# A change to a kernel

A Trainium2 kernel in Tile for eight cores. Each change is traced through the code before it is run; then its result is given, and at the end why.

## The inputs

From the reference program:

~~~python
kernel_name = 'mk_adaln_ffn_d1_seqx_r4_d3d012'
_drawn_inputs = setup_float32
def setup_float32(seed: int=0):
    np.random.seed(seed)
    _w = jnp.asarray
    def _rec_inputs():
        import jax
        import jax.numpy as jnp
        _rk = jax.random.key(0)
        x = -1.394e-06 + 0.9999 * jax.random.normal(jax.random.fold_in(_rk, 1), (4, 512, 512), jnp.float32)
        _lenS = 512 - jax.random.randint(jax.random.fold_in(_rk, 7), (4,), 0, max(1, 512 // 4) + 1, jnp.int32)
        _lenS2 = 512 - jax.random.randint(jax.random.fold_in(_rk, 8), (4,), 0, max(1, 512 // 4) + 1, jnp.int32)
        cond_2048 = -0.00499425 + 1.0058 * jax.random.normal(jax.random.fold_in(_rk, 11), (4, 512), jnp.float32)
        return (x, cond_2048)
    x, cond_2048 = _rec_inputs()
    def _L0_cond_setup():
        import jax, jax.numpy as jnp
        import numpy as np
        B, T, D = (16, 128, 512)
        key = jax.random.key(0)
        k0, k1, k2, k3 = jax.random.split(key, 4)
        scale = 1.0 / np.sqrt(D)
        return {'initial_state': jax.random.normal(k0, (B, D), jnp.float32), 'inputs': jax.random.normal(k1, (B, T, D), jnp.float32), 'W_ih': jax.random.normal(k2, (D, 3 * D), jnp.float32) * scale, 'W_hh': jax.random.normal(k3, (D, 3 * D), jnp.float32) * scale, 'b_ih': jnp.zeros((3 * D,), jnp.float32), 'b_hh': jnp.zeros((3 * D,), jnp.float32)}
    _L0_cond_all = _L0_cond_setup()
    _L0_cond_in = {k: v for k, v in _L0_cond_all.items() if k in ('W_ih', 'W_hh', 'b_ih', 'b_hh')}
    del _L0_cond_all
    def _L0_ffn_setup():
        import jax, jax.numpy as jnp
        import numpy as np
        B, T, D, E, H = (4, 512, 512, 4, 2048)
        TOPK = 2
        CAPACITY_FACTOR = 1
        key = jax.random.key(0)
        k0, k1, k2, k3 = jax.random.split(key, 4)
        x = jax.random.normal(k0, (B, T, D), dtype=jnp.float32)
        Wg = jax.random.normal(k1, (D, E), dtype=jnp.float32) * 0.02
        bg = jnp.zeros((E,), dtype=jnp.float32)
        W1 = jax.random.normal(k2, (E, D, H), dtype=jnp.float32) * (1.0 / np.sqrt(D))
        W2 = jax.random.normal(k3, (E, H, D), dtype=jnp.float32) * (1.0 / np.sqrt(H))
        return {'x': x, 'Wg': Wg, 'bg': bg, 'W1': W1, 'W2': W2}
    _L0_ffn_all = _L0_ffn_setup()
    _L0_ffn_in = {k: v for k, v in _L0_ffn_all.items() if k in ('Wg', 'bg', 'W1', 'W2')}
    del _L0_ffn_all
    return {'x': x, 'cond_2048': cond_2048, 'L0_cond_W_ih': _L0_cond_in['W_ih'], 'L0_cond_W_hh': _L0_cond_in['W_hh'], 'L0_cond_b_ih': _L0_cond_in['b_ih'], 'L0_cond_b_hh': _L0_cond_in['b_hh'], 'L0_ffn_Wg': _L0_ffn_in['Wg'], 'L0_ffn_bg': _L0_ffn_in['bg'], 'L0_ffn_W1': _L0_ffn_in['W1'], 'L0_ffn_W2': _L0_ffn_in['W2']}
def setup_float32(seed=0):
    import zlib
    import numpy as np
    out = dict(_drawn_inputs(seed))
    spreads = {'L0_cond_b_ih': (0.0, 0.1), 'L0_cond_b_hh': (0.0, 0.1), 'L0_ffn_bg': (0.0, 0.1)}
    factors = {'cond_2048': 3.948}
    for name, (base, spread) in spreads.items():
        noise = np.random.default_rng([zlib.crc32(name.encode()), seed]).standard_normal(out[name].shape)
        drawn = base * np.exp(spread * noise) if base else spread * noise
        out[name] = jnp.asarray(drawn.astype(out[name].dtype))
    for name, factor in factors.items():
        out[name] = (out[name] * factor).astype(out[name].dtype)
    return out
def setup_inputs():
    return {k: jnp.asarray(v).astype(jnp.bfloat16) for k, v in setup_float32(0).items()}
~~~

## The kernel

This version passes the check below.

~~~python
from contextlib import ExitStack
from concourse import mybir, bass
import concourse.tile as tile
from concourse.replica_groups import get_cc_xor_peer_info
BF = mybir.dt.bfloat16
F32 = mybir.dt.float32
AF = mybir.ActivationFunctionType
OP = mybir.AluOpType
AX = mybir.AxisListType
ALL = [list(range(8))]
L = 8
C = 64 // L
W = 16
M = 3
LEAD = W + M
NT = 88
NQ = NT // L
NCOL = 4 * C
E = 4
PIECES = ((0, 256), (256, 256))
NQP = len(PIECES)
CAP = 112
TOL = 2.0 ** -6
NEG = -1.0e30
PE_ORDER = "gr0 gr1 gn0 gt0 gz0 gn1 s0A s1A gz1 r0A r1A s0B n0A r0B s1B n1A n0B r1B z0A z0B n1B z1B i0 z1A gt1 i1"
SPLIT = "0A 0B 1A"
PE_FIRST = "gr1 gt0 gt1 gn1 r1A r1B n1A n1B gz0 z0A z0B gr0 r0A r0B gn0 n0A n0B gz1 z1A z1B i0 i1"
ACT_ORDER = "R0 R1 Z0 T0 Z1 T1"
DVE_ORDER = "m0 m1 y0 q0 y1 h0 q1 h1"
POOL_ORDER = "b0 b1 f1 c0 c1 f0"
NEEDS = {"R0": "r0A r0B s0A s0B", "R1": "r1A r1B s1A s1B", "Z0": "z0A z0B", "Z1": "z1A z1B", "T0": "i0", "T1": "i1",
         "b0": "Z0", "b1": "Z1", "m0": "R0 n0A n0B", "m1": "R1 n1A n1B", "i0": "m0 gt0", "i1": "m1 gt1", "y0": "Z0", "y1": "Z1",
         "q0": "T0 Z0", "q1": "T1 Z1", "h0": "q0 y0", "h1": "q1 y1", "f0": "q0 y0", "f1": "q1 y1", "c0": "h0", "c1": "h1",
         "d0": "R0", "d1": "R1",
         **{"s" + u + h: "gr" + u for u in "01" for h in "AB"},
         **{p + u + h: "g" + p + u for p in "rnz" for u in "01" for h in "AB"}}
def order(emit, *lists):
    lists = [(i, l.split()) for i, l in enumerate(lists)]
    done = set()
    todo = {o for _, l in lists for o in l}
    while any(l for _, l in lists):
        for i, l in lists:
            if l and all(n in done or n not in todo for n in NEEDS.get(l[0], "").split()):
                o = l.pop(0)
                done.add(o)
                emit(o, i)
                break
        else:
            raise ValueError("the lists cannot be merged")
def input_shard_spec():
    return {}
def kernel(tc, ins, outs):
    nc = tc.nc
    out = outs[0]
    x, cond = ins["x"], ins["cond_2048"]
    w1d, w2d = ins["L0_ffn_W1"], ins["L0_ffn_W2"]
    pid = nc.sync.partition_id()
    with ExitStack() as es:
        cst = es.enter_context(tc.sbuf_pool(name="cst", bufs=1))
        gsb = ExitStack()
        gp = gsb.enter_context(tc.sbuf_pool(name="gp", bufs=1))
        asb = ExitStack()
        ap_ = asb.enter_context(tc.sbuf_pool(name="ap", bufs=1))
        wih = [ap_.tile([128, 4, 512], BF, name=f"wih{g}") for g in range(3)]
        whh = [gp.tile([128, 4, 512], BF, name=f"whh{g}") for g in range(3)]
        xtok = ap_.tile([NT, 4, 512], BF, name="xtok")
        ET = mybir.EngineType
        ms = ExitStack()
        ms.enter_context(tc.manual_schedule(engines={ET.Activation, ET.DVE, ET.PE, ET.Pool, ET.SP}))
        xres = cst.tile([128, 2, 512], BF, name="xres")
        xr = x.rearrange("b t d -> t b d")
        for arm in tc.SwitchCoreId([ET.SP]):
            t0 = arm.logical % 8 * 64 - LEAD
            lo, hi = max(-t0, 0), min(512 - t0, NT)
            for a_, b_ in ((lo, hi), (0, lo), (hi, NT)) if hi - lo < NT else ((0, 64), (64, NT)):
                if a_ < b_:
                    t = (t0 + a_) % 512
                    nc.sync.dma_start(out=xtok[a_:b_], in_=xr[t:t + b_ - a_])
        rows = ap_.tile([40, 128], BF, name="rows")
        nc.scalar.dma_start(out=rows[0:12], in_=ins["L0_cond_b_ih"].rearrange("(j p) -> j p", p=128))
        nc.scalar.dma_start(out=rows[12:24], in_=ins["L0_cond_b_hh"].rearrange("(j p) -> j p", p=128))
        nc.scalar.dma_start(out=rows[24:40], in_=cond.rearrange("b (k p) -> (b k) p", p=128))
        wg8 = cst.tile([128, 4, 8], BF, name="wg8")
        wg = wg8[:, :, 0:E]
        bg8 = cst.tile([1, 8], BF, name="bg8")
        nc.gpsimd.memset(wg8[:], 0.0)
        nc.gpsimd.memset(bg8[:], NEG)
        bg = cst.tile([128, E], BF, name="bg")
        for g in (1, 2, 0):
            nc.sync.dma_start(out=wih[g][:], in_=ins["L0_cond_W_ih"].rearrange("(k p) n -> p k n", p=128)[:, :, g * 512:(g + 1) * 512])
        for g in (0, 2, 1):
            nc.sync.dma_start(out=whh[g][:], in_=ins["L0_cond_W_hh"].rearrange("(k p) n -> p k n", p=128)[:, :, g * 512:(g + 1) * 512])
        nc.sync.dma_start(out=bg8[:, 0:E], in_=ins["L0_ffn_bg"][:].unsqueeze(0))
        nc.sync.dma_start(out=wg, in_=ins["L0_ffn_Wg"].rearrange("(k p) e -> p k e", p=128))
        nc.sync.dma_start(out=bg[:], in_=ins["L0_ffn_bg"][:].unsqueeze(0).broadcast_to([128, E]))
        w1 = [cst.tile([128, 4, 2048], BF, name=f"w1_{e}") for e in range(E)]
        w2 = [cst.tile([128, 16, 512], BF, name=f"w2_{e}") for e in range(E)]
        for b in range(4):
            nc.sync.dma_start(out=xres[b % 2 * 64:b % 2 * 64 + 64, b // 2, :], in_=x[b, bass.ds(pid * 64, 64), :])
        for e in range(E):
            nc.sync.dma_start(out=w1[e][:], in_=w1d[e].rearrange("(k p) h -> p k h", p=128))
            nc.sync.dma_start(out=w2[e][:], in_=w2d[e].rearrange("(c p) d -> p c d", p=128))
        ones = cst.tile([128, 128], F32, name="ones")
        oneb = cst.tile([128, 128], BF, name="oneb")
        ident = cst.tile([128, 128], BF, name="ident")
        nc.vector.memset(oneb[:], 1.0)
        nc.vector.memset(ones[:], 1.0)
        nc.gpsimd.affine_select(out=ident[:], in_=ones[:], pattern=[[-1, 128]], compare_op=OP.is_equal, fill=0.0, base=0, channel_multiplier=1)
        pm = cst.tile([128, 8], F32, name="pm")
        nc.vector.memset(pm[:], 0.0)
        nc.vector.memset(pm[:, 0:1], 1.0)
        pid_v = nc.vector.partition_id()
        is0 = cst.tile([128, 1], F32, name="is0")
        big = cst.tile([128, 1], F32, name="big")
        nc.vector.tensor_copy(is0[:], pm[:, bass.ds(pid_v, 1)])
        nc.vector.tensor_scalar(out=big[:], in0=is0[:], scalar1=1.0e30, scalar2=None, op0=OP.mult)
        froz = cst.tile([128, NT], F32, name="froz")
        nc.vector.memset(froz[:], 0.0)
        nc.vector.tensor_copy(froz[:, 0:LEAD], big[:].broadcast_to([128, LEAD]))
        iot = cst.tile([128, CAP], BF, name="iot")
        nc.gpsimd.iota(iot[:], pattern=[[1, CAP]], base=0, channel_multiplier=0, allow_small_or_imprecise_dtypes=True)
        rme = cst.tile([24, 8], F32, name="rme")
        nc.gpsimd.iota(rme[:], pattern=[[-1, 8]], base=0, channel_multiplier=1, allow_small_or_imprecise_dtypes=True)
        s24 = cst.tile([24, 8], F32, name="s24")
        s24b = cst.tile([24, 8], F32, name="s24b")
        sel24 = cst.tile([24, 8, 128], BF, name="sel24")
        nc.gpsimd.tensor_scalar(out=s24[:], in0=rme[:], scalar1=0.0, scalar2=None, op0=OP.is_equal)
        for v in (8.0, 16.0):
            nc.gpsimd.tensor_scalar(out=s24b[:], in0=rme[:], scalar1=v, scalar2=None, op0=OP.is_equal)
            nc.gpsimd.tensor_add(s24[:], s24[:], s24b[:])
        nc.gpsimd.tensor_copy(sel24[:], s24[:].unsqueeze(2).broadcast_to([24, 8, 128]))
        identf = cst.tile([128, 128], F32, name="identf")
        nc.gpsimd.affine_select(out=identf[:], in_=ones[:], pattern=[[-1, 128]], compare_op=OP.is_equal, fill=0.0, base=0, channel_multiplier=1)
        kp = cst.tile([128, 6, 2, E], BF, name="kp")
        H = cst.tile([128, 4, 4, C, L], BF, name="H")
        hW = cst.tile([128, 4, NCOL], F32, name="hW")
        hL = cst.tile([128, 4, NCOL], F32, name="hL")
        hb = [gp.tile([128, 2, NCOL], BF, name=f"hb0{u}") for u in range(2)]
        hf = [gp.tile([128, 2, NCOL], F32, name=f"hf0{u}") for u in range(2)]
        bib = cst.tile([128, 24], BF, name="bib")
        bi, bh = bib[:, 0:12], bib[:, 12:24]
        h0 = cst.tile([128, 4, 4], BF, name="h0")
        bsum = cst.tile([128, 12], F32, name="bsum")
        bhn = gp.tile([128, 4, NCOL], BF, name="bhn")
        xT = ap_.tile([128, 4, 4, NT], BF, name="xT")
        gi = [[gp.tile([128, L, 2, 4, NQ], BF, name=f"gi{g}{u}") for u in range(2)] for g in range(3)]
        for u in range(2):
            nc.vector.memset(hf[u][:], 0.0)
        nc.scalar.preload_act_table(AF.Sigmoid)
        psA = gsb.enter_context(tc.psum_pool(name="psA", bufs=1))
        GI_BANKS = ("z0", "z1", "n0")
        with tc.psum_pool(name="pp", bufs=4) as pp, tc.psum_pool(name="pr_", bufs=1) as prw:
            wm = psA.tile([128, 512], F32, name="pz0")[:, 0:128]
            def busy(n):
                for _ in range(n):
                    nc.tensor.matmul(wm, oneb[:], oneb[:], start=True, stop=True)
            busy(31)
            prt = prw.tile([128, 40], BF, name="prt")
            nc.tensor.transpose(prt[:], rows[:], ident[0:40, 0:40])
            for b in range(4):
                pt = pp.tile([128, 4, NT], BF, name="pt")
                for k in range(4):
                    nc.tensor.transpose(pt[:, k, :], xtok[:, b, k * 128:(k + 1) * 128], ident[0:NT, 0:NT])
                if b % 2 == 0:
                    nc.scalar.activation(xT[:, :, b, :], pt[:], AF.Copy)
                else:
                    nc.vector.tensor_copy(xT[:, :, b, :], pt[:])
            nc.vector.tensor_copy(bib[:], prt[:, 0:24])
            nc.vector.tensor_copy(h0[:], prt[:, 24:40].rearrange("p (b k) -> p k b", b=4))
            nc.vector.tensor_copy(bsum[:], bi)
            nc.vector.tensor_add(bsum[:, 0:8], bsum[:, 0:8], bh[:, 0:8])
            nc.vector.tensor_copy(bhn[:], bh[:, 8:12].unsqueeze(2).broadcast_to([128, 4, NCOL]))
            n0 = W // L + 1
            for u in range(2):
                nc.vector.tensor_scalar(out=hf[u][:].rearrange("p k (b i) -> p k b i", b=4)[:, :, :, 0:n0],
                                        in0=h0[:, 2 * u:2 * u + 2].unsqueeze(3).broadcast_to([128, 2, 4, n0]), scalar1=is0[:], scalar2=None, op0=OP.mult)
        gs = [gp.tile([128, 8, C, M], F32, name=f"gs{u}") for u in range(2)]
        gt = [gp.tile([128, 8, C, M], F32, name=f"gt{u}") for u in range(2)]
        g0 = [gp.tile([128, 8, C], F32, name=f"g0{u}") for u in range(2)]
        gz = gp.tile([128, 8, C, M], F32, name="gz")
        lead = lambda g, u: gi[g][u][:, 0:M].rearrange("p r j b q -> p (j b) q r")[:, :, 0:C]
        kbi = lambda v: v.rearrange("p k (b i) -> p (k b) i", b=4)
        for i, j in enumerate((4, 5, 6, 7, 8, 9, 10, 11, 2, 3, 0, 1)):
            g, jj = j // 4, j % 4
            u = jj // 2
            pg = psA.tile([128, 512], F32, name="p" + GI_BANKS[i % 3])[:, 0:4 * NT].rearrange("p (b q r) -> p b q r", b=4, q=NQ)
            for k in range(4):
                nc.tensor.matmul(pg.rearrange("p b q r -> p (b q r)"), wih[g][:, k, jj * 128:(jj + 1) * 128], xT[:, k].rearrange("p b t -> p (b t)"), start=(k == 0), stop=(k == 3))
            dst = gi[g][u][:, :, jj % 2].rearrange("p r b q -> p b q r")
            if g == 1:
                nc.vector.scalar_tensor_tensor(out=dst, in0=pg, scalar=bsum[:, j:j + 1], in1=froz[:].rearrange("p (q r) -> p q r", r=L).unsqueeze(1).broadcast_to([128, 4, NQ, L]), op0=OP.add, op1=OP.add)
            elif j in (9, 11, 0):
                nc.vector.tensor_scalar(out=dst, in0=pg, scalar1=bsum[:, j:j + 1], scalar2=None, op0=OP.add)
            else:
                nc.scalar.activation(dst, pg, AF.Identity, bias=bsum[:, j:j + 1])
            if g == 1 and j % 2:
                nc.scalar.activation(gs[u][:], lead(1, u), AF.Sigmoid)
                nc.gpsimd.tensor_mul(g0[u][:], gs[u][:, :, :, 0], kbi(hf[u][:]))
            if g == 2 and j % 2:
                eng = (nc.gpsimd, nc.vector)[u]
                nc.scalar.activation(gt[u][:], lead(2, u), AF.Tanh)
                if u:
                    eng.scalar_tensor_tensor(out=gt[u][:], in0=gs[u][:], scalar=1.0, in1=gt[u][:], op0=OP.subtract, op1=OP.mult)
                else:
                    eng.tensor_scalar(out=gz[:], in0=gs[u][:], scalar1=-1.0, scalar2=None, op0=OP.add)
                    eng.tensor_mul(gt[u][:], gz[:], gt[u][:])
                h = kbi(hf[u][:])
                for m in range(M):
                    if m:
                        eng.tensor_mul(g0[u][:], h, gs[u][:, :, :, m])
                    if m == M - 1:
                        eng.tensor_sub(kbi(hb[u][:]), g0[u][:], gt[u][:, :, :, m])
                    eng.tensor_sub(h, g0[u][:], gt[u][:, :, :, m])
        ms.close()
        asb.close()
        st = gsb.enter_context(tc.sbuf_pool(name="st", bufs=2))
        ps = gsb.enter_context(tc.psum_pool(name="ps", bufs=1))
        S = W + L
        v4 = lambda t: t.rearrange("p j (b i) -> p j b i", b=4)
        hs = [t[:] for t in hb]
        fs = [t[:] for t in hf]
        ms = ExitStack()
        ms.enter_context(tc.manual_schedule(engines={mybir.EngineType.Activation, mybir.EngineType.DVE, mybir.EngineType.PE, mybir.EngineType.Pool}))
        T = lambda n, dt: [st.tile([128, 2, NCOL], dt, name=f"{n}{u}")[:] for u in range(2)]
        for s in range(S):
            r_, q0 = (M + s) % L, (M + s) // L
            full = {n: (psA if n in GI_BANKS else ps).tile([128, 512], F32, name=f"p{n}") for n in [g + u for g in "rnzt" for u in "01"]}
            acc = {g: [full[g + u][:, 0:2 * NCOL].rearrange("p (k c) -> p k c", k=2) for u in "01"] for g in "rnzt"}
            rg, t1, nn, z, zh, q, hs2 = T("rg", F32), T("t1", BF), T("nn", F32), T("z", F32), T("zh", F32), T("q", BF), T("hb", BF)
            zb = T("zb", BF)
            if s == W - 1:
                fs2 = [hW[:, 2 * u:2 * u + 2] for u in range(2)]
            elif s == S - 1:
                fs2 = [hL[:, 2 * u:2 * u + 2] for u in range(2)]
            else:
                fs2 = T("hf", F32)
            hv = [H[:, 2 * u:2 * u + 2, :, :, s - W] for u in range(2)] if s >= W else None
            GI = {"r": 0, "z": 1, "t": 2}
            def emit(o, i):
                if o[0] == "d":
                    nc.tensor.matmul(full["r" + o[1]][:, 256:384], oneb[:], oneb[:], start=True, stop=True, skip_group_check=True)
                elif o[0] == "g":
                    g, u = o[1], int(o[2])
                    if g == "n":
                        nc.tensor.matmul(acc["n"][u], ident[:], bhn[:, 2 * u:2 * u + 2], start=True, stop=False, skip_group_check=True)
                    else:
                        nc.tensor.matmul(v4(acc[g][u]), ident[:], gi[GI[g]][u][:, r_, :, :, q0:q0 + C], start=True, stop=False, skip_group_check=True)
                elif o[0] in "rnzs":
                    u, kh = int(o[1]), "AB".index(o[2])
                    split = o[1:] in SPLIT.split() and s > 0 and o[0] in "rs"
                    if o[0] == "s" and not split:
                        return
                    src = (zbs if o[0] == "s" else qs if split else hs)[kh]
                    for j in (2 * u, 2 * u + 1):
                        for k in (2 * kh, 2 * kh + 1):
                            nc.tensor.matmul(acc["r" if o[0] == "s" else o[0]][u][:, j % 2, :], whh["rzn".index("r" if o[0] == "s" else o[0])][:, k, j * 128:(j + 1) * 128], src[:, k % 2, :],
                                             start=False, stop=(k == 3 and o[0] != "s"), skip_group_check=True)
                else:
                    u = int(o[1])
                    if o[0] == "i":
                        nc.tensor.matmul(acc["t"][u], ident[:], t1[u], start=False, stop=True, skip_group_check=True)
                    elif o[0] == "R":
                        nc.scalar.activation(rg[u], acc["r"][u], AF.Sigmoid)
                    elif o[0] == "Z":
                        nc.scalar.activation(z[u], acc["z"][u], AF.Sigmoid)
                    elif o[0] == "T":
                        nc.scalar.activation(nn[u], acc["t"][u], AF.Tanh, scale=-1.0)
                    elif o[0] == "m":
                        nc.vector.tensor_mul(t1[u], rg[u], acc["n"][u])
                    elif o[0] == "y":
                        (nc.vector, nc.gpsimd)[i - 2].tensor_mul(zh[u], z[u], fs[u])
                    elif o[0] == "f":
                        nc.gpsimd.tensor_add(fs2[u], zh[u], q[u])
                    elif o[0] == "b" and "AB"[u] in SPLIT and s < S - 1:
                        (nc.vector, nc.gpsimd)[i - 2].tensor_mul(zb[u], z[u], fs[u])
                    elif o[0] == "c" and W <= s < S - 1:
                        if i == 1:
                            nc.scalar.activation(hv[u], v4(hs2[u]), AF.Copy)
                        else:
                            nc.gpsimd.tensor_copy(hv[u], v4(hs2[u]))
                    elif o[0] == "q":
                        nc.vector.scalar_tensor_tensor(out=q[u], in0=z[u], scalar=1.0, in1=nn[u], op0=OP.subtract, op1=OP.mult)
                    elif o[0] == "h":
                        nc.vector.tensor_add(v4(hs2[u]) if s < S - 1 else hv[u], v4(zh[u]), v4(q[u]))
            order(emit, PE_ORDER if s else PE_FIRST, ACT_ORDER, DVE_ORDER, POOL_ORDER)
            hs, fs, zbs, qs = hs2, fs2, zb, q
        for _ in range(5):
            nc.tensor.matmul(full["r0"][:, 256:384], oneb[:], oneb[:], start=True, stop=True, skip_group_check=True)
        ms.close()
        gsb.close()
        fps = ExitStack()
        fp = fps.enter_context(tc.sbuf_pool(name="fp", bufs=1))
        ms = ExitStack()
        ms.enter_context(tc.manual_schedule(engines={ET.Activation, ET.DVE, ET.PE, ET.Pool, ET.SP}))
        bad = cst.tile([1, 1], mybir.dt.int32, name="bad")
        hL4 = hL[:].rearrange("p k (b i) -> p k b i", b=4)
        hW4 = hW[:].rearrange("p k (b i) -> p k b i", b=4)
        Hv = H[:].rearrange("p k b i s -> p k (b i s)")
        F = lambda n, sh, dt=F32: fp.tile(sh, dt, name=n)
        htok = [F(f"htok{g}", [128, 512], BF) for g in range(2)]
        key, dd, na, asg, prob, rs = (F(n, [128, 2, E]) for n in ("key", "dd", "na", "asg", "prob", "rs"))
        lrk = [[F(f"lrk{e}{g}", [128, 1]) for g in range(2)] for e in range(E)]
        pr2 = F("pr2", [128, 2, E])
        kT = F("kT", [24, 128], BF)
        mx = F("mx", [128, 2, 8])
        sm = F("sm", [128, 2])
        kS = F("kS", [1, E, 2, 128])
        S = [F(f"S{e}", [128, 2, CAP], BF) for e in range(E)]
        SpT = [F(f"SpT{e}", [CAP, 2, 128], BF) for e in range(E)]
        tokT = [[F(f"tokT{e}{u}", [128, 2, CAP], BF) for u in range(2)] for e in range(E)]
        h1 = [F(f"h1_{e}", [128, 16, CAP], BF) for e in range(E)]
        ks, wt, occ = (F(n, [CAP, E]) for n in ("ks", "wt", "occ"))
        nks = F("nks", [CAP, 1])
        cnt, w = ([F(f"{n}{e}", [CAP, 1]) for e in range(E)] for n in ("cnt", "w"))
        jl = F("jl", [128, 2, 128], BF)
        ev = F("ev", [128, 41])
        dj = F("dj", [128, 4, 4, C - 1])
        kbs = ExitStack()
        kbp = kbs.enter_context(tc.sbuf_pool(name="kbp", bufs=1))
        kB = [kbp.tile([CAP, 16, 128], F32, name=f"kB{e}") for e in range(E)]
        kD = nc.dram_tensor("kD", [8, 2 * E * 128], F32)
        pd = ExitStack()
        pda = pd.enter_context(tc.psum_pool(name="pda", bufs=1))
        pdb_ = ExitStack()
        pdb = pdb_.enter_context(tc.psum_pool(name="pdb", bufs=1))
        pl = pdb.tile([128, 2, 8], F32, name="pl")
        lg = pl[:, :, 0:E]
        ptg = [pda.tile([128, 2, CAP], F32, name=f"ptg{u}") for u in range(2)]
        def busy(n):
            for _ in range(n):
                nc.tensor.matmul(ptg[0][:].rearrange("p k c -> p (k c)")[:, 0:128], oneb[:], oneb[:], start=True, stop=True)
        for g in range(2):
            nc.tensor.matmul(pl[:, g, :], oneb[0:1, :], bg8[:], start=True, stop=False)
            for k in range(4):
                nc.tensor.matmul(pl[:, g, :], Hv[:, k, g * 128:(g + 1) * 128], wg8[:, k, :], start=False, stop=(k == 3))
        for g in range(2):
            nc.vector.max(out=mx[:, g, :], in_=pl[:, g, :])
        nc.vector.tensor_add(sm[:], mx[:, :, 0], mx[:, :, 1])
        nc.vector.tensor_tensor(out=na[:], in0=lg, in1=mx[:, :, 1:2].broadcast_to([128, 2, E]), op=OP.is_lt)
        nc.vector.scalar_tensor_tensor(out=dd[:], in0=lg, scalar=2.0, in1=sm[:].unsqueeze(2).broadcast_to([128, 2, E]), op0=OP.mult, op1=OP.subtract)
        nc.vector.scalar_tensor_tensor(out=key[:], in0=na[:], scalar=NEG, in1=dd[:], op0=OP.mult, op1=OP.add)
        pk = pdb.tile([24, 128], BF, name="pk")
        ph = pdb.tile([128, 2, 4, 128], BF, name="ph")
        for g in range(2):
            for k in range(4):
                nc.tensor.transpose(ph[:, g, k, :], Hv[:, k, g * 128:(g + 1) * 128], ident[:])
        for g in range(2):
            nc.scalar.activation(htok[g][:], ph[:, g].rearrange("p k d -> p (k d)"), AF.Copy)
        nc.scalar.activation(prob[:], dd[:], AF.Sigmoid)
        nc.scalar.preload_act_table(AF.Gelu)
        nc.gpsimd.tensor_scalar(out=asg[:], in0=na[:], scalar1=-1.0, scalar2=1.0, op0=OP.mult, op1=OP.add)
        nc.gpsimd.tensor_copy(kp[:, 0], key[:])
        nc.gpsimd.tensor_sub(rs[:], key[:], kp[:, 0])
        nc.gpsimd.tensor_copy(kp[:, 1], rs[:])
        nc.gpsimd.tensor_sub(kp[:, 2], rs[:], kp[:, 1])
        nc.gpsimd.tensor_copy(kp[:, 3], asg[:])
        nc.gpsimd.tensor_mul(prob[:], prob[:], asg[:])
        nc.gpsimd.tensor_copy(kp[:, 4], prob[:])
        nc.gpsimd.tensor_sub(pr2[:], prob[:], kp[:, 4])
        nc.gpsimd.tensor_copy(kp[:, 5], pr2[:])
        busy(10)
        pbl = [pda.tile([128, 2, 2, 128], F32, name=f"pbl{i}") for i in range(2)]
        at = lambda e: pbl[0][:, e // 3] if e in (0, 3) else pbl[1][:, e - 1]
        def keys(e):
            if e == 0:
                for g in range(2):
                    nc.tensor.matmul(at(0)[:, g, :], key[:, g, 0:1].broadcast_to([128, 128]), identf[:], start=True, stop=True)
            else:
                for g in range(2):
                    nc.tensor.matmul(at(e)[:, g, :], sel24[:, g * E + e, :], kT[:], start=True, stop=True)
        def rank(e):
            for g in range(2):
                nc.vector.tensor_scalar(out=jl[:], in0=at(e), scalar1=key[:, g, e:e + 1], scalar2=None, op0=OP.is_gt, op1=OP.add, accum_out=lrk[e][g][:])
            for g in range(2):
                nc.vector.tensor_scalar(out=S[e][:, g, :], in0=iot[:], scalar1=lrk[e][g][:], scalar2=None, op0=OP.is_equal)
        def gather(e):
            for k in range(4):
                for g in range(2):
                    nc.tensor.matmul(ptg[k // 2][:, k % 2, :], htok[g][:, k * 128:(k + 1) * 128], S[e][:, g, :], start=(g == 0), stop=(g == 1))
            for u in range(2):
                if e == 0 and u == 0:
                    nc.scalar.activation(tokT[e][u][:], ptg[u][:], AF.Copy)
                else:
                    nc.vector.tensor_copy(tokT[e][u][:], ptg[u][:])
        def up(e, q):
            p = p1.tile([128, 4, CAP], F32, name="ph1")
            for c in range(4):
                for k in range(4):
                    c_ = 4 * q + c
                    nc.tensor.matmul(p[:, c, :], w1[e][:, k, c_ * 128:(c_ + 1) * 128], tokT[e][k // 2][:, k % 2, :], start=(k == 0), stop=(k == 3))
            nc.scalar.activation(h1[e][:, 4 * q:4 * q + 4, :], p[:], AF.Gelu)
        def slots():
            pks = pq.tile([CAP, E, 6], F32, name="pks")
            psT = pq.tile([CAP, E, 2, 128], BF, name="psT")
            for e in range(E):
                for g in range(2):
                    nc.tensor.matmul(pks[:, e], S[e][:, g, :], kp[:, :, g, e], start=(g == 0), stop=(g == 1))
            for e in range(E):
                for g in range(2):
                    nc.tensor.transpose(psT[:, e, g, :], S[e][:, g, :], ident[:])
            nc.vector.tensor_reduce(out=ks[:], in_=pks[:, :, 0:3], axis=AX.X, op=OP.add)
            nc.vector.tensor_reduce(out=wt[:], in_=pks[:, :, 4:6], axis=AX.X, op=OP.add)
            nc.vector.tensor_copy(occ[:], pks[:, :, 3])
            nc.vector.tensor_scalar(out=nks[:], in0=ks[:, 3:4], scalar1=-1.0, scalar2=None, op0=OP.mult)
            for e in range(E):
                nc.vector.tensor_copy(SpT[e][:], psT[:, e])
        def cut(e):
            if e < 3:
                nc.vector.tensor_scalar(out=kB[e][:], in0=kB[e][:], scalar1=ks[:, e:e + 1], scalar2=None, op0=OP.is_gt, op1=OP.add, accum_out=cnt[e][:])
            else:
                nc.scalar.activation(kB[e][:], kB[e][:], AF.Sign, bias=nks[:], accum_out=cnt[e][:])
            nc.gpsimd.tensor_scalar(out=cnt[e][:], in0=cnt[e][:], scalar1=511.5 if e < 3 else -1024.0, scalar2=None, op0=OP.is_lt)
            nc.gpsimd.tensor_mul(w[e][:], wt[:, e:e + 1], cnt[e][:])
            nc.gpsimd.tensor_mul(cnt[e][:], cnt[e][:], occ[:, e:e + 1])
            nc.gpsimd.tensor_mul(ev[0:CAP, 32 + e:33 + e], cnt[e][:], occ[:, e:e + 1])
        nc.gpsimd.memset(ev[:], 0.0)
        keys(0)
        busy(14)
        nc.tensor.transpose(pk[:], kp[:, 0:3].rearrange("p s g e -> p (s g e)"), ident[:])
        rank(0)
        nc.vector.tensor_copy(kT[:], pk[:])
        gather(0)
        for e in range(1, E):
            keys(e)
        pdb_.close()
        p1 = pd.enter_context(tc.psum_pool(name="p1", bufs=2))
        pq = pd.enter_context(tc.psum_pool(name="pq", bufs=1))
        rank(1)
        nc.scalar.activation(kS[:, 0:4:3], pbl[0][0:1], AF.Copy)
        nc.scalar.activation(kS[:, 1:3], pbl[1][0:1], AF.Copy)
        with tc.collective(replica_groups=ALL, shared_outs=[kD[:]], sems=1) as cc:
            (rv,) = cc.sems
            inc = cc.remote_dma_broadcast_einops(kD[:], kS[:].rearrange("o e g p -> o (e g p)"), remote_sem=rv, repeat="R o f -> S (R o) f")
            cc.wait_inc(rv, inc, acquire=[kD[:]])
        nc.gpsimd.tensor_copy(ev[:, 0:16].rearrange("p (k b) -> p k b", k=4), hL4[:, :, :, C - 1])
        nc.gpsimd.tensor_copy(ev[:, 16:32].rearrange("p (k b) -> p k b", k=4), hW4[:, :, :, 0])
        nc.gpsimd.tensor_sub(dj[:], hL4[:, :, :, 0:C - 1], hW4[:, :, :, 1:C])
        nc.gpsimd.tensor_add(ev[:, 36:40], asg[:, 0, :], asg[:, 1, :])
        kDv = kD[:].rearrange("r (e g p) -> e r (g p)", g=2, e=E)
        for e in range(E):
            nc.sync.dma_start(out=kB[e][:].rearrange("p (r g) k -> p r (g k)", g=2), in_=kDv[e].unsqueeze(0).broadcast_to([CAP, 8, 256]))
        up(0, 0)
        up(0, 1)
        gather(1)
        rank(2)
        up(0, 2)
        up(0, 3)
        rank(3)
        gather(2)
        up(1, 0)
        up(1, 1)
        gather(3)
        up(1, 2)
        slots()
        cut(0)
        up(1, 3)
        nc.vector.tensor_reduce(out=ev[:, 40:41], in_=dj[:].rearrange("p k b i -> p (k b i)"), axis=AX.X, op=OP.max, apply_absolute_value=True)
        cut(1)
        cut(2)
        for e in (2, 3):
            for q in range(4):
                up(e, q)
        cut(3)
        kbs.close()
        late = fps.enter_context(tc.sbuf_pool(name="late", bufs=1))
        evA = late.tile([128, 8, 41], F32, name="evA")
        y = [late.tile([CAP, E, PIECES[q][1]], BF, name=f"y{q}") for q in range(NQP)]
        outl = [[late.tile([128, PIECES[q][1]], BF, name=f"outl{q}{g}") for g in range(2)] for q in range(NQP)]
        pd.close()
        p2 = fps.enter_context(tc.psum_pool(name="p2", bufs=3))
        po = fps.enter_context(tc.psum_pool(name="po", bufs=4))
        LQ, HW = NQP - 1, PIECES[-1][1] // 2
        ylast = [late.tile([CAP, HW], BF, name=f"ylast{h}") for h in range(2)]
        def down(q, after=None):
            for e in range(E):
                c0, n = PIECES[q]
                for h in range(2 if q == LQ and e == E - 1 else 1):
                    n_ = HW if q == LQ and e == E - 1 else n
                    dst = ylast[h][:] if n_ < n else y[q][:, e, :]
                    py = p2.tile([CAP, 512], F32, name="py")[:, 0:n_]
                    for c in range(16):
                        nc.tensor.matmul(py, h1[e][:, c, :], w2[e][:, c, c0 + h * n_:c0 + (h + 1) * n_], start=(c == 0), stop=(c == 15))
                    nc.vector.tensor_scalar(out=dst, in0=py, scalar1=w[e][:], scalar2=None, op0=OP.mult)
                if e == 0 and after:
                    after()
        def back(q):
            for g in range(2):
                pout = po.tile([128, 512], F32, name="pout")[:, 0:PIECES[q][1]]
                for e in range(E):
                    nc.tensor.matmul(pout, SpT[e][:, g, :], y[q][:, e, :], start=(e == 0), stop=(e == E - 1))
                nc.vector.tensor_add(outl[q][g][:], pout, xres[:, g, PIECES[q][0]:sum(PIECES[q])])
        def back_last():
            q, c0 = LQ, PIECES[-1][0]
            for g in range(2):
                pout = [po.tile([128, 512], F32, name="pout")[:, 0:HW] for h in range(2)]
                for h in range(2):
                    for e in range(E - 1):
                        nc.tensor.matmul(pout[h], SpT[e][:, g, :], y[q][:, e, h * HW:(h + 1) * HW], start=(e == 0), stop=False)
                for h in range(2):
                    nc.tensor.matmul(pout[h], SpT[E - 1][:, g, :], ylast[h][:], start=False, stop=True)
                    nc.vector.tensor_add(outl[q][g][:, h * HW:(h + 1) * HW], pout[h], xres[:, g, c0 + h * HW:c0 + (h + 1) * HW])
        down(0)
        with tc.collective(replica_groups=ALL, shared_outs=[evA[:]], sems=1) as cc:
            (rv,) = cc.sems
            inc = cc.remote_dma_broadcast_einops(evA[:], ev[:], remote_sem=rv, repeat="R p f -> S p R f")
            cc.wait_inc(rv, inc, acquire=[evA[:]])
        for q in range(1, NQP):
            down(q, lambda: back(q - 1))
        back_last()
        weigh(nc, tc, fp, evA, oneb, bad)
        recp = fps.enter_context(tc.sbuf_pool(name="recp", bufs=1))
        rec = [[recp.tile([128, 8, PIECES[q][1]], BF, name=f"rec{q}{g}") for g in range(2)] for q in range(NQP)]
        with tc.collective(replica_groups=ALL, shared_outs=[t[:] for l in rec for t in l], sems=2 * NQP) as cc:
            for arm in tc.SwitchCoreId([ET.Pool, ET.SP]):
                me = arm.logical % 8
                peer = get_cc_xor_peer_info(arm.logical, me, node_id_4=arm.node_id_4)
                for q in range(NQP):
                    for g in range(2):
                        for lo in (0, 64):
                            cc.remote_dma(rec[q][g][lo:lo + 64, me, :], outl[q][g][lo:lo + 64, :], remote_sem=cc.sems[2 * q + g],
                                          pid=peer.peer_pid, routing_id=peer.peer_routing_id, dma_engine_mask=peer.peer_dma_mask)
                if me == 0:
                    total = sum(get_cc_xor_peer_info(arm.logical + r, r, node_id_4=arm.node_id_4).peer_dma_mask.bit_count() for r in range(8))
                    for q in range(NQP):
                        for g in range(2):
                            cc.wait_inc(cc.sems[2 * q + g], 2 * total, acquire=[rec[q][g][:]])
                            for h in range(2):
                                nc.sync.dma_start(out=out[2 * g + h].rearrange("(r t) d -> t r d", r=8)[:, :, PIECES[q][0]:sum(PIECES[q])], in_=rec[q][g][64 * h:64 * h + 64])
        ms.close()
        fps.close()
        flag = nc.values_load(bad[0:1, 0:1], min_val=0, max_val=1)
        with tc.If(flag != 0):
            plain(tc, ins, out, ident, oneb, ones, bsum, bh, h0, wg, bg, w1, w2)
def weigh(nc, tc, fp, evA, oneb, bad):
    F = lambda n, sh, dt=F32: fp.tile(sh, dt, name=n)
    with tc.psum_pool(name="pf", bufs=1) as pf:
        djx = F("djx", [128, 7, 16])
        md = F("md", [128, 2])
        tal = F("tal", [128, 8, 9], BF)
        nc.gpsimd.tensor_sub(djx[:], evA[:, 0:7, 0:16], evA[:, 1:8, 16:32])
        nc.gpsimd.tensor_copy(tal[:, :, 0:8], evA[:, :, 32:40])
        nc.vector.tensor_reduce(out=md[:, 0:1], in_=djx[:].rearrange("p r f -> p (r f)"), axis=AX.X, op=OP.max, apply_absolute_value=True)
        nc.vector.tensor_reduce(out=md[:, 1:2], in_=evA[:, :, 40], axis=AX.X, op=OP.max)
        nc.vector.tensor_scalar(out=md[:], in0=md[:], scalar1=TOL, scalar2=None, op0=OP.is_le)
        nc.vector.tensor_mul(tal[:, :, 8], md[:, 0:1].broadcast_to([128, 8]), md[:, 1:2].broadcast_to([128, 8]))
        pf_ = pf.tile([1, 8, 9], F32, name="pf_")
        nc.tensor.matmul(pf_[:].rearrange("o r f -> o (r f)"), oneb[:, 0:1], tal[:].rearrange("p r f -> p (r f)"), start=True, stop=True)
        tt = F("tt", [1, 16])
        good = F("good", [1, 6])
        gm = F("gm", [1, 1])
        nc.vector.tensor_reduce(out=tt[:, 0:9], in_=pf_[:].rearrange("o r f -> o f r"), axis=AX.X, op=OP.add)
        nc.vector.tensor_reduce(out=tt[:, 9:10], in_=tt[:, 4:8], axis=AX.X, op=OP.add)
        nc.vector.tensor_scalar(out=tt[:, 4:8], in0=tt[:, 4:8], scalar1=512.0, scalar2=None, op0=OP.min)
        nc.vector.tensor_tensor(out=good[:, 0:4], in0=tt[:, 0:4], in1=tt[:, 4:8], op=OP.is_equal)
        nc.vector.tensor_scalar(out=good[:, 4:5], in0=tt[:, 8:9], scalar1=1024.0, scalar2=None, op0=OP.is_equal)
        nc.vector.tensor_scalar(out=good[:, 5:6], in0=tt[:, 9:10], scalar1=4096.0, scalar2=None, op0=OP.is_equal)
        nc.vector.tensor_reduce(out=gm[:], in_=good[:], axis=AX.X, op=OP.min)
        nc.vector.tensor_scalar(out=bad[:], in0=gm[:], scalar1=0.5, scalar2=None, op0=OP.is_lt)
def plain(tc, ins, out, ident, oneb, ones, bsum, bh, h0, wg, bg, w1, w2):
    nc = tc.nc
    x = ins["x"]
    with ExitStack() as es:
        sp = es.enter_context(tc.sbuf_pool(name="sp", bufs=1))
        hT = sp.tile([128, 4, 4, 512], BF, name="s_hT")
        with tc.sbuf_pool(name="sg", bufs=1) as sg, tc.psum_pool(name="sps", bufs=1) as sps:
            wi = sg.tile([128, 4, 1536], BF, name="s_wi")
            wh = sg.tile([128, 4, 1536], BF, name="s_wh")
            nc.sync.dma_start(out=wi[:], in_=ins["L0_cond_W_ih"].rearrange("(k p) n -> p k n", p=128))
            nc.sync.dma_start(out=wh[:], in_=ins["L0_cond_W_hh"].rearrange("(k p) n -> p k n", p=128))
            hb = sg.tile([128, 4, 4], BF, name="s_hb")
            hf = sg.tile([128, 4, 4], F32, name="s_hf")
            nc.vector.tensor_copy(hb[:], h0[:])
            nc.vector.tensor_copy(hf[:], h0[:])
            bhf = sg.tile([128, 4], F32, name="s_bhf")
            nc.vector.tensor_copy(bhf[:], bh[:, 8:12])
            bb = lambda v: v.unsqueeze(2).broadcast_to([128, 4, 4])
            with tc.For_i(0, 512, 1) as t:
                xt = sg.tile([128, 4, 4], BF, name="s_xt")
                for b in range(4):
                    nc.sync.dma_start(out=xt[:, :, b], in_=x[b, bass.ds(t, 1), :].rearrange("o (k p) -> p (o k)", p=128))
                P = [sps.tile([128, 4, 4], F32, name=f"s_p{i}") for i in range(4)]
                for i, g, src in ((0, 0, 2), (1, 1, 2), (2, 2, 0), (3, 2, 1)):
                    for j in range(4):
                        ops = [(wi, xt)] if src == 0 else [(wh, hb)] if src == 1 else [(wi, xt), (wh, hb)]
                        for o, (w, m) in enumerate(ops):
                            for k in range(4):
                                nc.tensor.matmul(P[i][:, j, :], w[:, k, (4 * g + j) * 128:(4 * g + j + 1) * 128], m[:, k, :],
                                                 start=(o == 0 and k == 0), stop=(o == len(ops) - 1 and k == 3))
                T = [sg.tile([128, 4, 4], F32, name=f"s_t{i}") for i in range(4)]
                for i, bias in ((0, bsum[:, 0:4]), (1, bsum[:, 4:8]), (2, bsum[:, 8:12]), (3, bhf[:])):
                    nc.vector.tensor_add(T[i][:], P[i][:], bb(bias))
                nc.scalar.activation(T[0][:], T[0][:], AF.Sigmoid)
                nc.scalar.activation(T[1][:], T[1][:], AF.Sigmoid)
                nc.vector.tensor_mul(T[3][:], T[3][:], T[0][:])
                nc.vector.tensor_add(T[3][:], T[3][:], T[2][:])
                nc.scalar.activation(T[3][:], T[3][:], AF.Tanh)
                nc.vector.tensor_mul(T[2][:], T[1][:], hf[:])
                nc.vector.scalar_tensor_tensor(out=T[0][:], in0=T[1][:], scalar=1.0, in1=T[3][:], op0=OP.subtract, op1=OP.mult)
                nc.vector.tensor_sub(hf[:], T[2][:], T[0][:])
                nc.vector.tensor_copy(hb[:], hf[:])
                nc.vector.tensor_copy(hT[:, :, :, bass.ds(t, 1)], hb[:].unsqueeze(3))
        hv = hT[:].rearrange("p k b t -> p k (b t)")
        NG = 16
        wgt = sp.tile([128, NG, E], F32, name="s_wgt")
        with tc.sbuf_pool(name="sr", bufs=1) as sr:
            lg = sr.tile([128, NG, E], F32, name="s_lg")
            key = sr.tile([128, NG, E], F32, name="s_key")
            asg = sr.tile([128, NG, E], F32, name="s_asg")
            kA = sr.tile([12, NG, 128], BF, name="s_kA")
            with tc.psum_pool(name="sl", bufs=1) as sl:
                pl = sl.tile([128, NG, E], F32, name="s_pl")
                for G in range(NG):
                    for k in range(4):
                        nc.tensor.matmul(pl[:, G, :], hv[:, k, G * 128:(G + 1) * 128], wg[:, k, :], start=(k == 0), stop=(k == 3))
                nc.vector.tensor_add(lg[:], pl[:], bg[:].unsqueeze(1).broadcast_to([128, NG, E]))
            c1 = sr.tile([128, NG], F32, name="s_c1")
            rnk = sr.tile([128, NG, E], F32, name="s_rnk")
            nc.vector.memset(rnk[:], 0.0)
            for e in range(E):
                for f in range(E):
                    if e != f:
                        nc.vector.tensor_tensor(out=c1[:], in0=lg[:, :, f], in1=lg[:, :, e], op=OP.is_ge if f < e else OP.is_gt)
                        nc.vector.tensor_add(rnk[:, :, e], rnk[:, :, e], c1[:])
            nc.vector.tensor_scalar(out=asg[:], in0=rnk[:], scalar1=1.5, scalar2=None, op0=OP.is_lt)
            al = sr.tile([128, NG, E], F32, name="s_al")
            sm = sr.tile([128, NG], F32, name="s_sm")
            nc.vector.tensor_mul(al[:], asg[:], lg[:])
            nc.vector.tensor_reduce(out=sm[:], in_=al[:], axis=AX.X, op=OP.add)
            nc.vector.scalar_tensor_tensor(out=key[:], in0=lg[:], scalar=2.0, in1=sm[:].unsqueeze(2).broadcast_to([128, NG, E]), op0=OP.mult, op1=OP.subtract)
            nc.scalar.activation(wgt[:], key[:], AF.Sigmoid)
            nc.vector.tensor_mul(key[:], key[:], asg[:])
            nc.vector.tensor_scalar(out=al[:], in0=asg[:], scalar1=1.0, scalar2=-NEG, op0=OP.subtract, op1=OP.mult)
            nc.vector.tensor_add(key[:], key[:], al[:])
            kp = sr.tile([128, NG, 3, E], BF, name="s_kp")
            nc.vector.tensor_copy(kp[:, :, 0], key[:])
            nc.vector.tensor_sub(al[:], key[:], kp[:, :, 0])
            nc.vector.tensor_copy(kp[:, :, 1], al[:])
            nc.vector.tensor_sub(kp[:, :, 2], al[:], kp[:, :, 1])
            with tc.psum_pool(name="sk", bufs=2) as sk:
                for G in range(NG):
                    pk = sk.tile([12, 128], BF, name="s_pk")
                    nc.tensor.transpose(pk[:], kp[:, G].rearrange("p s e -> p (s e)"), ident[:])
                    nc.vector.tensor_copy(kA[:, G, :], pk[:])
            idx = sr.tile([128, NG * 128], F32, name="s_idx")
            tix = sr.tile([128, NG], F32, name="s_tix")
            nc.gpsimd.iota(idx[:], pattern=[[1, NG * 128]], base=0, channel_multiplier=0, allow_small_or_imprecise_dtypes=True)
            nc.gpsimd.iota(tix[:], pattern=[[128, NG]], base=0, channel_multiplier=1, allow_small_or_imprecise_dtypes=True)
            rme = sr.tile([12, E], F32, name="s_rme")
            s12 = sr.tile([12, E], F32, name="s_s12")
            s12b = sr.tile([12, E], F32, name="s_s12b")
            sel12 = sr.tile([12, E, 128], BF, name="s_sel12")
            nc.gpsimd.iota(rme[:], pattern=[[-1, E]], base=0, channel_multiplier=1, allow_small_or_imprecise_dtypes=True)
            nc.vector.tensor_scalar(out=s12[:], in0=rme[:], scalar1=0.0, scalar2=None, op0=OP.is_equal)
            for v in (4.0, 8.0):
                nc.vector.tensor_scalar(out=s12b[:], in0=rme[:], scalar1=v, scalar2=None, op0=OP.is_equal)
                nc.vector.tensor_add(s12[:], s12[:], s12b[:])
            nc.vector.tensor_copy(sel12[:], s12[:].unsqueeze(2).broadcast_to([12, E, 128]))
            cg = sr.tile([128, NG, E], F32, name="s_cg")
            ce = sr.tile([128, NG, E], F32, name="s_ce")
            jk = sr.tile([128, NG * 128], BF, name="s_jk")
            before = sr.tile([128, NG * 128], BF, name="s_before")
            with tc.psum_pool(name="sb", bufs=1) as sb:
                for e in range(E):
                    pb = sb.tile([128, NG * 128], F32, name="s_pb")
                    for h in range(4):
                        nc.tensor.matmul(pb[:, h * 512:(h + 1) * 512], sel12[:, e, :], kA[:, 4 * h:4 * h + 4, :].rearrange("q g p -> q (g p)"), start=True, stop=True)
                    for G in range(NG):
                        nc.vector.tensor_scalar(out=jk[:], in0=pb[:], scalar1=key[:, G, e:e + 1], scalar2=None, op0=OP.is_gt, op1=OP.add, accum_out=cg[:, G, e:e + 1])
                        nc.vector.tensor_scalar(out=before[:], in0=idx[:], scalar1=tix[:, G:G + 1], scalar2=None, op0=OP.is_lt)
                        nc.vector.scalar_tensor_tensor(out=jk[:], in0=pb[:], scalar=key[:, G, e:e + 1], in1=before[:], op0=OP.is_equal, op1=OP.mult, accum_out=ce[:, G, e:e + 1])
            nc.vector.tensor_add(cg[:], cg[:], ce[:])
            nc.vector.tensor_scalar(out=cg[:], in0=cg[:], scalar1=511.5, scalar2=None, op0=OP.is_lt)
            nc.vector.tensor_mul(cg[:], cg[:], asg[:])
            nc.vector.tensor_mul(wgt[:], wgt[:], cg[:])
        xf = x.rearrange("b t d -> (b t) d")
        of = out.rearrange("b t d -> (b t) d")
        with tc.sbuf_pool(name="sf", bufs=1) as sf, tc.psum_pool(name="sfp", bufs=2) as sfp, tc.psum_pool(name="sfq", bufs=1) as sfq:
            with tc.For_i(0, NG, 1) as G:
                xg = sf.tile([128, 512], BF, name="s_xg")
                nc.sync.dma_start(out=xg[:], in_=xf[bass.ds(G * 128, 128), :])
                wc = sf.tile([128, 1, E], F32, name="s_wc")
                nc.vector.tensor_copy(wc[:], wgt[:, bass.ds(G, 1), :])
                acc = sf.tile([128, 512], F32, name="s_acc")
                nc.vector.tensor_copy(acc[:], xg[:])
                hg = sf.tile([128, 4, 128], BF, name="s_hg")
                nc.vector.tensor_copy(hg[:], hv[:, :, bass.ds(G * 128, 128)])
                for e in range(E):
                    h1 = sf.tile([128, 16, 128], BF, name="s_h1")
                    for q in range(4):
                        ph = sfp.tile([128, 4, 128], F32, name="s_ph")
                        for c in range(4):
                            for k in range(4):
                                c_ = 4 * q + c
                                nc.tensor.matmul(ph[:, c, :], w1[e][:, k, c_ * 128:(c_ + 1) * 128], hg[:, k, :], start=(k == 0), stop=(k == 3))
                        nc.scalar.activation(h1[:, 4 * q:4 * q + 4, :], ph[:], AF.Gelu)
                    py = sfq.tile([128, 512], F32, name="s_py")
                    for c in range(16):
                        nc.tensor.matmul(py, h1[:, c, :], w2[e][:, c, :], start=(c == 0), stop=(c == 15))
                    nc.vector.scalar_tensor_tensor(out=acc[:], in0=py, scalar=wc[:, 0, e:e + 1], in1=acc[:], op0=OP.mult, op1=OP.add)
                og = sf.tile([128, 512], BF, name="s_og")
                nc.vector.tensor_copy(og[:], acc[:])
                nc.sync.dma_start(out=of[bass.ds(G * 128, 128), :], in_=og[:])
~~~

## The check

Each version is built for the chip and then run in the instruction-level simulator with its race detector on. The run must end, and the outputs must be finite and agree with the reference within bounds. A version can fail by a data race, a semaphore race, a deadlock, NaN or inf, wrong values, a read of memory that it has not written, or a refusal by the build. The simulator fills memory that was never written with NaN and refuses most reads of bytes that still belong to an earlier tile. Tile gives a tile its slot at its first write; tiles of one tag take their slots in the order in which the code first writes them, while other ready work may be reordered; a deadlock over slots is found when the kernel is built.

## Change 1, to the kernel above

~~~diff
--- before.py
+++ after.py
@@ -150,7 +150,8 @@
         psA = gsb.enter_context(tc.psum_pool(name="psA", bufs=1))
         GI_BANKS = ("z0", "z1", "n0")
         with tc.psum_pool(name="pp", bufs=4) as pp, tc.psum_pool(name="pr_", bufs=1) as prw:
-            wm = psA.tile([128, 512], F32, name="pz0")[:, 0:128]
+            gbank = [psA.tile([128, 512], F32, name="p" + n) for n in GI_BANKS]
+            wm = gbank[0][:, 0:128]
             def busy(n):
                 for _ in range(n):
                     nc.tensor.matmul(wm, oneb[:], oneb[:], start=True, stop=True)
@@ -182,10 +183,11 @@
         kbi = lambda v: v.rearrange("p k (b i) -> p (k b) i", b=4)
         for i, j in enumerate((4, 5, 6, 7, 8, 9, 10, 11, 2, 3, 0, 1)):
             g, jj = j // 4, j % 4
+            used = NT if i < 3 else M + W + 64
             u = jj // 2
-            pg = psA.tile([128, 512], F32, name="p" + GI_BANKS[i % 3])[:, 0:4 * NT].rearrange("p (b q r) -> p b q r", b=4, q=NQ)
+            pg = gbank[i % 3][:, 0:4 * NT].rearrange("p (b q r) -> p b q r", b=4, q=NQ)
             for k in range(4):
-                nc.tensor.matmul(pg.rearrange("p b q r -> p (b q r)"), wih[g][:, k, jj * 128:(jj + 1) * 128], xT[:, k].rearrange("p b t -> p (b t)"), start=(k == 0), stop=(k == 3))
+                nc.tensor.matmul(pg.rearrange("p b q r -> p b (q r)")[:, :, 0:used], wih[g][:, k, jj * 128:(jj + 1) * 128], xT[:, k, :, 0:used], start=(k == 0), stop=(k == 3))
             dst = gi[g][u][:, :, jj % 2].rearrange("p r b q -> p b q r")
             if g == 1:
                 nc.vector.scalar_tensor_tensor(out=dst, in0=pg, scalar=bsum[:, j:j + 1], in1=froz[:].rearrange("p (q r) -> p q r", r=L).unsqueeze(1).broadcast_to([128, 4, NQ, L]), op0=OP.add, op1=OP.add)
~~~

### Trace

1. The diff, hunk by hunk.
 - Hunk 1: the single `wm` tile becomes `gbank`, three [128, 512] F32 tiles in `psA` with tags `pz0`, `pz1`, `pn0`. `wm` is now columns 0:128 of `gbank[0]`.
 - Hunk 2a: `used = NT if i < 3 else M + W + 64`, which is 88 for i = 0..2 and 3 + 16 + 64 = 83 for i = 3..11.
 - Hunk 2b: `pg` is a view of `gbank[i % 3]`, not a fresh tile per trip.
 - Hunk 2c: the projection matmul writes and reads only columns 0:`used` of each batch.

2. PSUM space. `psA` has the same three tags with `bufs=1`, `pp` takes four banks and `prt` one, 8 in all. Later `ps` holds r0, r1, n1, t0, t1, five banks beside three. The count is unchanged.

3. Operands. For i = 3 the output is `pg.rearrange("p b q r -> p b (q r)")[:, :, 0:83]`, shape [128, 4, 83], steps 88 and 1. q and r merge because q steps 8 and r steps 1. The moving operand `xT[:, k, :, 0:used]` is [128, 4, 83], same shape. 332 output columns lie within elements 0..346, inside the 512 of one bank. The Trainium skill's PSUM page calls non-contiguous patterns slow, not illegal. Legal.

4. Who writes columns 83..87 of each batch before the full-width reads of `pg`? i = 0 (j=4) writes all 352 elements of z0, i = 1 all of z1, i = 2 all of n0. i = 3, 6, 9 reuse z0; i = 4, 7, 10 reuse z1; i = 5, 8, 11 reuse n0. Because the tile object is kept, those are bytes of the same tile, not an earlier one. No NaN fill and no foreign bytes are read.

5. Does `start=(k == 0)` at i = 3 spoil columns 83..87? It clears written-bits over the whole bank. The skill's PSUM page states that only bits are cleared and unwritten bytes keep their data, readable by VectorE and ScalarE. No later k-matmul touches those columns either, so nothing accumulates there. They hold the finite j=4, 5, 6 sums. Within 0:83, k = 0 overwrites and k = 1..3 add, as intended.

6. Are the stale values consumed? `dst` receives all 88, so `gi` at t = 83..87 is wrong for j other than 4, 5, 6.
 - Main loop: `gi[..][:, r_, :, :, q0:q0 + C]`. s = 0: r_ = 3, q0 = 0, t = 3..59. s = 12: 15 gives r_ = 7, q0 = 1, q up to 8, t up to 71. s = 20: 23 gives r_ = 7, q0 = 2, t up to 79. s = 23: 26 gives r_ = 2, q0 = 3, q up to 10, t up to 82.
 - `lead` takes r 0..2 and q 0..7, t up to 58.
 The highest t consumed is 82 and 83 columns are computed. The bound fits exactly; t = 83..87 would need r 3..7 at q = 10, which only s > 23 reaches.

7. Ordering with the kept tile. Formerly the matmul of i = 3 waited for the slot of i = 0. Now it overwrites columns that the i = 0 `scalar_tensor_tensor` reads, a write-after-read on one tile, and Tile tracks those and sets the semaphores. The reader of i = 3 overlaps the k = 3 matmul's columns, so it follows that stop; its columns 83..87 come from an earlier matmul on the same in-order engine. Matmul and reader therefore never share the bank unordered.

8. Could the wait form a cycle? PE trip i waits for the reader of trip i - 3, emitted earlier on ACT or DVE; that reader waits only for earlier PE work. The `gt`/`g0` chains do not wait on later projections. No cycle.

9. `busy(31)` writes `wm`, then i = 0 overwrites the same columns with `start=True`, both on PE in program order. z1 and n0 get their slots at i = 1 and 2. The step loop's `pz0`, `pz1`, `pn0` tiles come after `gbank`'s last use at i = 11; their first writes wait for its release, and no later line names `gbank`. `psA` outlives `pp` and `prw`, so use after that `with` is in scope.

10. Weighing. No fault remains. The riskiest new access is the 88-wide read of `pg` from i = 3 on; it is closed by the full-width first writes at i < 3 into the same kept tile, and by the index limit 82 at s = 23. The forecast is a pass with unchanged results.

Verdict before the run: it passes the check (chance of passing: 90 in 100).

### Result

The version passed the check.

## Why change 1 passed

A near version read memory that it had not written, or went out of bounds:

~~~text
concourse.bass_interp.WorkerFailure: Worker process crashed during simulation: 1 (exit code 1), 2 (exit code 1), 3 (exit code 1), 4 (exit code 1), 5 (exit code 1), 6 (exit code 1), 7 (exit code 1), 8 (exit code 1)
Worker 1 raised RuntimeError: Attempt to read data for psum tensor pz0_1336 (id: 10) accessed memory that's potentially conflicting with
- pz0_1316 (line 187, id: 7)
(The other workers' errors are in this exception's `raised`, and on stderr.)
~~~

From that version to this one:

~~~diff
--- before.py
+++ after.py
@@ -151,5 +151,6 @@
         GI_BANKS = ("z0", "z1", "n0")
         with tc.psum_pool(name="pp", bufs=4) as pp, tc.psum_pool(name="pr_", bufs=1) as prw:
-            wm = psA.tile([128, 512], F32, name="pz0")[:, 0:128]
+            gbank = [psA.tile([128, 512], F32, name="p" + n) for n in GI_BANKS]
+            wm = gbank[0][:, 0:128]
             def busy(n):
                 for _ in range(n):
@@ -185,5 +186,5 @@
             used = NT if i < 3 else M + W + 64
             u = jj // 2
-            pg = psA.tile([128, 512], F32, name="p" + GI_BANKS[i % 3])[:, 0:4 * NT].rearrange("p (b q r) -> p b q r", b=4, q=NQ)
+            pg = gbank[i % 3][:, 0:4 * NT].rearrange("p (b q r) -> p b q r", b=4, q=NQ)
             for k in range(4):
                 nc.tensor.matmul(pg.rearrange("p b q r -> p b (q r)")[:, :, 0:used], wih[g][:, k, jj * 128:(jj + 1) * 128], xT[:, k, :, 0:used], start=(k == 0), stop=(k == 3))
~~~

From i = 3 the matmuls write only `used` = 3 + 16 + 64 = 83 of 88 columns per batch, while all three evacuation forms (`scalar_tensor_tensor`, `tensor_scalar`, `activation`) still read all of `pg`. Columns 83..87 could therefore have been another tile's bytes. The line that prevents it is `gbank = [psA.tile([128, 512], F32, name="p" + n) for n in GI_BANKS]`, together with `pg = gbank[i % 3]...`. One tile per bank lives through all twelve trips, and trips 0..2 run with `used = NT`, so all 352 elements that `pg` covers in each bank are written under the tile that later trips read.

The near version made a fresh `psA.tile` each trip. Its message, "pz0_1336 ... potentially conflicting with pz0_1316", names two tiles of tag `pz0`: the later one was read where the bytes still belonged to an earlier one. Likely these are the i = 3 and i = 0 tiles. The lines that differ remove exactly that change of owner. The rule, that most reads of bytes that still belong to an earlier tile are refused, is stated by the check, and the message shows one such refusal.

The leftover values do no harm. `start=(k == 0)` clears bits, not data, by the PSUM page, and the consumers stop at t = 82: at s = 23, `r_` = 2, `q0` = 3 and q reaches 10, so 8·10 + 2 = 82.

On a chip. No chip run of this version is shown, and a pass in the simulator leaves that open.

The trace in hindsight. The forecast was right. Step 4 decided it: the kept tile is fully written at i = 0, 1, 2 before any 83-column trip. Step 6 closes the values: recounted, t = 83..87 are r 3..7 at q = 10, and q = 10 is reached only at `q0` = 3, whose steps s = 21, 22, 23 have `r_` = 0, 1, 2. `lead` ends at q = 7, r = 2, so t = 58. Steps 3 and 7 hold, and so does the conclusion of step 8: 332 written elements within one bank, tracked overwrites, no cycle. One reason in step 8 is false: the reader does not wait "only for earlier PE work", since it also takes `bsum`, which DVE writes; those writes are emitted before the loop, so they close no cycle.

One range is loosely written. Step 6 says "s = 0: r_ = 3, q0 = 0, t = 3..59"; the true range is t = 3, 11, ..., 59, eight values, which agrees only at its ends.

The pass settles the full-width read of `pg`, which step 10 named as the riskiest access.

To carry over. When a matmul into a rotating PSUM tile is narrowed but its reader stays full width, check that the unwritten columns were written earlier under the same tile object, and that no consumer's largest index reaches them.
